# Routed-expert block loop: input transposes and splits, destinations and row weights moved earlier in the software pipeline on PE, ScalarE and VectorE, with a third weight buffer

A Trainium2 kernel in raw Bass, reviewed for correctness before it was run.

## The reference

~~~python
import numpy as np
import jax
import jax.numpy as jnp
def _softmax(x, axis=-1):
    return jax.nn.softmax(x, axis=axis)
def _gelu(x):
    return jax.nn.gelu(x, approximate=True)
def _silu(x):
    return jax.nn.silu(x)
def _sigmoid(x):
    return jax.nn.sigmoid(x)
def _layernorm(x, axis=-1, eps=1e-05):
    m = jnp.mean(x, axis=axis, keepdims=True)
    v = jnp.var(x, axis=axis, keepdims=True)
    return (x - m) / jnp.sqrt(v + eps)
def _scatter_add(tgt, idx, src, axis=0):
    return tgt.at[idx].add(src)
def _segment_sum(src, seg, n):
    return jax.ops.segment_sum(src, seg, n)
kernel_name = 'mk_seq_postln_d1_jaxref_r4_feef26'
def setup_inputs(seed: int=0):
    np.random.seed(seed)
    _w = jnp.asarray
    def _L0_attn_setup():
        import jax, jax.numpy as jnp
        import numpy as np
        B, N, C = (8, 1024, 256)
        key = jax.random.key(seed)
        k1, k2, k3 = jax.random.split(key, 3)
        x = jax.random.normal(k1, (B, N, C), dtype=jnp.float32)
        w_qkv = jax.random.normal(k2, (3 * C, C), dtype=jnp.float32) * C ** (-0.5)
        w_conv1 = jax.random.normal(k3, (C,), dtype=jnp.float32) * C ** (-0.5)
        return {'x': x, 'w_qkv': w_qkv, 'w_conv1': w_conv1}
    _L0_attn_in = _L0_attn_setup()
    def _L0_ffn_setup():
        import jax, jax.numpy as jnp
        import numpy as np
        D = 256
        H = 192
        E = 8
        K = 2
        NS = 2
        ROUTE_SCALE = 1.0
        def _gated_mlp(x, w1, w2):
            h = x @ w1.T
            y, g = jnp.split(h, 2, axis=-1)
            return y * jax.nn.silu(g) @ w2.T
        key = jax.random.key(seed)
        ks = jax.random.split(key, 6)
        s = 0.02
        return {'x': jax.random.normal(ks[0], (2, 256, D), jnp.float32), 'gate_w': jax.random.normal(ks[1], (E, D), jnp.float32) * s, 'W1': jax.random.normal(ks[2], (E, 2 * H, D), jnp.float32) * s, 'W2': jax.random.normal(ks[3], (E, D, H), jnp.float32) * s, 'Ws1': jax.random.normal(ks[4], (2 * NS * H, D), jnp.float32) * s, 'Ws2': jax.random.normal(ks[5], (D, NS * H), jnp.float32) * s}
    _L0_ffn_in = _L0_ffn_setup()
    _d = {'L0_attn_x': _L0_attn_in['x'], 'L0_attn_w_qkv': _L0_attn_in['w_qkv'], 'L0_attn_w_conv1': _L0_attn_in['w_conv1'], 'L0_ffn_gate_w': _L0_ffn_in['gate_w'], 'L0_ffn_W1': _L0_ffn_in['W1'], 'L0_ffn_W2': _L0_ffn_in['W2'], 'L0_ffn_Ws1': _L0_ffn_in['Ws1'], 'L0_ffn_Ws2': _L0_ffn_in['Ws2']}
    _x0 = _d['L0_attn_x']
    _d['L0_attn_x'] = jax.random.normal(jax.random.fold_in(jax.random.key(seed), 1), (2, 2048, 256), dtype=_x0.dtype)
    del _x0
    return _d
def reference(L0_attn_x, L0_attn_w_qkv, L0_attn_w_conv1, L0_ffn_gate_w, L0_ffn_W1, L0_ffn_W2, L0_ffn_Ws1, L0_ffn_Ws2):
    def _L0_attn_ref(x, w_qkv, w_conv1):
        import jax, jax.numpy as jnp
        import numpy as np
        B, N, C = (8, 1024, 256)
        b, n, c = x.shape
        scale = c ** (-0.5)
        qkv = jnp.einsum('bnc,dc->bnd', x, w_qkv)
        q = qkv[..., :c]
        k = qkv[..., c:2 * c]
        v = qkv[..., 2 * c:]
        agent = jnp.einsum('bnc,c->bn', q, w_conv1)
        agent_attn = jax.nn.softmax(jnp.einsum('bn,bnc->bc', agent * scale, k), axis=-1)
        agent_v = jax.nn.softmax(jnp.einsum('bc,bnc->bn', agent_attn, v), axis=-1)
        agent_v = jnp.einsum('bn,bnc->bc', agent_v, v)
        agent_tok = jax.nn.softmax(agent[:, :, None], axis=-1)
        return agent_tok * agent_v[:, None, :]
    def _L0_ffn_ref(x, gate_w, W1, W2, Ws1, Ws2):
        import jax, jax.numpy as jnp
        import numpy as np
        D = 256
        H = 192
        E = 8
        K = 2
        NS = 2
        ROUTE_SCALE = 1.0
        def _gated_mlp(x, w1, w2):
            h = x @ w1.T
            y, g = jnp.split(h, 2, axis=-1)
            return y * jax.nn.silu(g) @ w2.T
        x_shape = x.shape
        xf = x.reshape(-1, D)
        T = xf.shape[0]
        scores = jax.nn.softmax((xf @ gate_w.T).astype(jnp.float32), axis=-1)
        top_vals, top_idx = jax.lax.top_k(scores, K)
        weights = (top_vals * ROUTE_SCALE).astype(x.dtype)
        w_dense = jnp.zeros((T, E), x.dtype).at[jnp.arange(T)[:, None], top_idx].set(weights)
        h = jnp.einsum('td,ehd->teh', xf, W1)
        y, g = jnp.split(h, 2, axis=-1)
        eo = jnp.einsum('teh,edh->ted', y * jax.nn.silu(g), W2)
        z = jnp.einsum('te,ted->td', w_dense, eo)
        z = z + _gated_mlp(xf, Ws1, Ws2)
        return z.reshape(x_shape)
    x = L0_attn_x
    x = _layernorm(x + _L0_attn_ref(x, L0_attn_w_qkv, L0_attn_w_conv1), axis=-1)
    x = _layernorm(x + _L0_ffn_ref(x, L0_ffn_gate_w, L0_ffn_W1, L0_ffn_W2, L0_ffn_Ws1, L0_ffn_Ws2), axis=-1)
    return x
_drawn_inputs = setup_inputs
def setup_inputs(seed=0):
    import zlib
    import numpy as np
    out = dict(_drawn_inputs(seed))
    spreads = {}
    factors = {'L0_ffn_gate_w': 8.0,
     'L0_ffn_W1': 8.0,
     'L0_ffn_W2': 8.0,
     'L0_ffn_Ws1': 2.875,
     'L0_ffn_Ws2': 2.794}
    for name, (base, spread) in spreads.items():
        noise = np.random.default_rng([zlib.crc32(name.encode()), seed]).standard_normal(out[name].shape)
        drawn = base * np.exp(spread * noise) if base else spread * noise
        out[name] = jnp.asarray(drawn.astype(out[name].dtype))
    for name, factor in factors.items():
        out[name] = (out[name] * factor).astype(out[name].dtype)
    return out
~~~

## The kernel before

This version passed the check below.

Parts that the change does not touch are left out, as marked.

~~~python
from contextlib import ExitStack
import numpy as np
import concourse.bass as bass
import concourse.mybir as mybir
F32 = mybir.dt.float32
F32R = mybir.dt.float32r
I32 = mybir.dt.int32
BF16 = mybir.dt.bfloat16
ALU = mybir.AluOpType
ACT = mybir.ActivationFunctionType
AX = mybir.AxisListType
RMAX = bass.bass_isa.ReduceOp.max
RADD = bass.bass_isa.ReduceOp.add
P = 128
B, N, C = 2, 2048, 256
TB = N // P
NT = B * TB
KC = C // P
E, K, H = 8, 2, 192
F = 2 * H
HS = 384
MC = HS // P
G = 4
GT = G * P
NG = NT // G
NP = NG // 2
EPS = 1e-5
NEAREST = 1.5 * 2.0 ** 23
SCALE = float(C) ** -0.5
CAP = B * N + P
BLOCKS = (K * B * N + E * (P - 1)) // P
NBK = -(-BLOCKS // 4) * 4
PAIRS = NBK // 2
IDLE = NBK - K * B * N // P
ROWS = E * CAP + IDLE * P
CX = C + 2 + E
DUMMY = K * B * N
OUTS = DUMMY + NBK * P
HR = H - P
RING = 1536
FULL = 16
FULL_AFTER = 3
PHASES = NG - FULL_AFTER + 3
SEGS = PHASES * E
HIDDEN = 3
LAST = NG - 1
CHUNKS = (2, 0, 1)
HALF = NG - 0.5
BY_BLOCK = PAIRS - 4
assert FULL * P <= K * FULL_AFTER * GT - E * (P - 1) and FULL % 4 == 0
def closed_pairs(groups):
    return -(-((K * int(groups * GT) + E * (P - 1)) // P) // 2)
# ... lines 53 to 60 left out
def post_norm_layer(nc, x, w_qkv, w_kv_t, w_conv, gate_t, w1_t, w2_t, ws1_t, ws2_t, out):
    rows_in = nc.dram_tensor("rows_in", [ROWS, CX], F32, kind="Internal").ap()
    rows_out = nc.dram_tensor("rows_out", [OUTS, C], F32, kind="Internal").ap()
    with ExitStack() as ctx:
        def sb(name, shape, dt=F32):
            return ctx.enter_context(nc.sbuf_tensor(name, shape, dt))
        def sem(name):
            return ctx.enter_context(nc.semaphore(name))
# ... lines 69 to 79 left out
        with nc.sbuf_tensor("bx", [P, 4, GT], F32R) as bx:
# ... lines 81 to 96 left out
        rstd = sb("rstd", [P, NT])
        minus = sb("minus", [P, NT])
        row0 = sb("row0", [P, C])
        junk = sb("junk", [P, 2, C])
        sums1 = sb("sums1", [P, C])
        rowsum = sb("rowsum", [P, NT])
        nmean = sb("nmean", [P, NT])
        square = sb("square", [P, NT])
        vareps = sb("vareps", [P, NT])
        rough = sb("rough", [P, NT])
        half = sb("half", [P, 2 * G])
        rn = sb("rn", [P, 2, G])
        slot = sb("slot", [P, NT, K], I32)
        token = sb("token", [P, NT])
        row = sb("row", [P, 4])
        spare = sb("spare", [P, NBK])
        place = sb("place", [P, NBK], I32)
        logits = sb("logits", [P, G, E])
        i8 = sb("i8", [P, G, 8], mybir.dt.uint32)
        sel = sb("sel", [P, K, G, E])
        chosen = sb("chosen", [P, (G + 1) * E], BF16)
        slotf = sb("slotf", [P, G, E])
        begin = sb("begin", [P, E])
        squares = sb("squares", [P, 2, C], BF16)
        below = sb("below", [P, 4, E])
        tanh = sb("tanh", [P, 4, E])
        exps = sb("exps", [P, 2, 4, E])
        share = sb("share", [P, 2, 4])
        second = sb("second", [P, 2, 4])
        weight = sb("weight", [P, 2, 4])
        onesb = sb("onesb", [P, P], BF16)
        trib = sb("trib", [P, P], BF16)
        ln2t = sb("ln2t", [P, 5, NT])
        ebase = sb("ebase", [P, E])
        above = sb("above", [P, E])
        under = sb("under", [P, E])
        tc = sb("tc", [P, 2, E])
        starts = sb("starts", [P, 2, E])
        taken = sb("taken", [P, E])
        middle = sb("middle", [P, E])
        ends = sb("ends", [P, PHASES, E])
        lens = sb("lens", [P, PHASES, E])
        upto = sb("upto", [P, SEGS])
        unit = sb("unit", [P, SEGS])
        turn = sb("turn", [P, PHASES, E])
        base = sb("base", [P, SEGS + 1])
        jump = sb("jump", [P, SEGS])
        passed = sb("passed", [P, 2, SEGS])
        entry = sb("entry", [P, 3])
        jcol = sb("jcol", [P, 1])
        eblock = sb("eblock", [P, E])
        clear = sb("clear", [P, CX])
        eota = sb("eota", [P, E])
        zrow = sb("zrow", [1, E], I32)
        brow = sb("brow", [1, NBK], I32)
        bexpf = sb("bexpf", [P, NBK])
        pack = sb("pack", [1, NBK // 4])
        packed = sb("packed", [1, NBK // 4], I32)
        bank = ctx.enter_context(nc.psum_tensor("bank", [P, 8, 512], F32))
# ... lines 156 to 223 left out
        s_st = [sem(f"rows_stored{n}") for n in range(4)]
        s_below, s_tanh, s_weight = sem("logits_below"), sem("tanh"), sem("row_weights")
        s_soft = [sem(f"row_{n}") for n in ("denominators", "reciprocals", "exps", "sums", "shares", "seconds")]
        s_got = [sem(f"results_added{q}") for q in range(NG - 2)]
        s_last_in = [[sem(f"last_results{n}_{k}") for k in range(K)] for n in range(4)]
# ... lines 229 to 239 left out
        DVE = ["g_row", "g", "max", "rcp", "col", "lmax", "mrow", "neg", "prcp", "s_row", "s"]
        PE = ["g", "g_spread", "logits", "col", "r", "lmax_t", "lmax_b", "psum", "s_spread", "value"]
        SCALAR = ["exp", "p"]
# ... lines 243 to 248 left out
        LN_AHEAD = 2
        EARLY = 10
        DOTS = ([("agent", 0, t) for t in range(TB)] + [("agent", 1, t) for t in range(EARLY)]
# ... lines 252 to 256 left out
        NEWTONS = [(0, 2 * G), (2 * G, 4 * G), (4 * G, 5 * G), (5 * G, 6 * G), (6 * G, 7 * G), (7 * G, NT)]
        MEASURED = {19: (0, 0), 20: (0, 1), 21: (1, 0), 22: (1, 1), 24: (2, 0), 25: (2, 1), 27: (3, 0), 28: (3, 1),
                    31: (4, 0), 32: (4, 1), 36: (5, 0)}
        SCALED = {24: 0, 30: 1, 34: 2}
        FINISHED = {25: (0, 0), 26: (0, 1), 27: (1, 0), 28: (1, 1), 31: (2, 0), 32: (2, 1), 33: (3, 0), 34: (3, 1),
                    35: (4, 0), 36: (4, 1)}
        STATS = [(q, h) for q in range(NG) for h in range(2)]
# ... lines 264 to 267 left out
        SPANS = [slice(0, FULL), slice(FULL, NBK)]
# ... lines 269 to 285 left out
        def result(j, b):
            if j >= BY_BLOCK and (b or j == PAIRS - 1):
                return banks[j % 2][:, 0:C]
            return bank_y[:, b * C:(b + 1) * C]
# ... lines 290 to 292 left out
        def pairs(step):
            for j in range(PAIRS + 2):
                step(j, lambda d, j=j: j + d if 0 <= j + d < PAIRS else None)
        def parts(s1, s2, a, b, r):
            return ([s1[:].rearrange("p k f -> p (k f)"), s2[:].rearrange("p m c -> p (m c)")]
                    + [a[:, 2 * n:2 * n + 2].rearrange("p e k f -> p (e k f)") for n in range(4)]
                    + [w[:, 4 * n:4 * n + 4].rearrange("p e c -> p (e c)") for w in (b, r) for n in range(2)])
        HI = parts(ws1hi, ws2hi, w1hi, w2hi, w2rhi)
        LO = parts(ws1lo, ws2lo, w1lo, w2lo, w2rlo)
        PIECES = len(HI)
        DMAS = [1, 1, 2, 2, 2, 2, 1, 1, 2, 2]
        RAW = [ring[n % 3][:, 0:HI[n].shape[1]] for n in range(PIECES)]
        @block.sync
        def _(sp):
# ... lines 307 to 372 left out
            sp.wait_ge(s_pad, 16 * (IDLE + E))
            for j in range(FULL // 2, PAIRS):
                load_rows(j, rows)
                if j + 1 < PAIRS:
                    rows = rows_of(j + 1)
            results = rows_out[0:DUMMY].rearrange("(k b p j) c -> k b p j c", k=K, b=B, p=P)
# ... lines 379 to 399 left out
            load_last(2, closed_pairs(HALF))
            load_last(3, PAIRS)
            store_groups([5, 6])
            sp.wait_ge(s_fin, 2 * NG - 1)
# ... lines 404 to 409 left out
        def _(pool):
# ... lines 411 to 477 left out
            for q in range(NG):
                pool.wait_ge(s_slot, q + 1)
                for t in range(G):
                    if t == 2 and 0 < q < NG - 2:
                        rough_rstd(q + 2)
                    for k in range(K):
                        pool.indirect_dma_start(
                            rows_in[0:E * CAP, :], bass.IndirectOffsetOnAxis(slot[:, q * G + t, k:k + 1], 0),
                            x2[q % 2][:, t, :], None).then_inc(s_sc[q % 2], 16)
                if q == 0:
                    rough_rstd(2)
# ... lines 489 to 496 left out
            def rough_rstd2(n):
                first, last = NEWTONS[n]
                tiles = slice(first, last)
                pool.wait_ge(s_var, stat_at(last // G - 1, 1))
                pool.tensor_scalar(ln2[0][:, tiles], mv[:, tiles, 1], EPS, None, ALU.add).then_inc(s_vare, 1)
                pool.wait_ge(s_vare, n + 1)
                pool.tensor_tensor(ln2[1][:, tiles], ln2[0][:, tiles], half[:, 0:last - first], ALU.pow).then_inc(s_rough, 1)
            ADDS = {12: (0, 0), 13: (1, 0), 14: (0, 1), 16: (1, 1), 17: (2, 0), 19: (2, 1), 20: (3, 0), 22: (3, 1), 24: (4, 0),
                    26: (4, 1), 29: (5, 0), 31: (5, 1)}
            ROUGH = {21: 0, 27: 1, 31: 2}
            def scale_and_shift(n):
# ... lines 508 to 520 left out
                pool.wait_ge(s_p, done + 5)
                pool.tensor_scalar(shift, work, -1.0, None, ALU.mult).then_inc(s_pshift, 1)
            for j in range(PAIRS):
                if j % 2 == 0:
                    pool.wait_ge(s_to, j // 2 + 1)
# ... lines 526 to 529 left out
                for b in range(width(j)):
                    if j >= BY_BLOCK:
                        pool.wait_ge(s_byev, results_signalled(j) + b + 1)
                    pool.indirect_dma_start(
                        rows_out[:, :], bass.IndirectOffsetOnAxis(place[:, 2 * j + b:2 * j + b + 1], 0),
                        by[j % 4][:, b * C:(b + 1) * C], None).then_inc(s_st[j % 4], 16)
                if j in ADDS:
                    q, k = ADDS[j]
# ... lines 538 to 547 left out
        def _(act):
            def high(n):
                act.wait_ge(s_raw[n], 16 * DMAS[n])
                act.activation(HI[n], RAW[n], ACT.Copy).then_inc(s_whi, 1)
            def token_exp(b):
                act.wait_ge(s_tsh, b + 1)
                act.activation(tok[:, b, :], tok2[:, b, :], ACT.Exp).then_inc(s_tex, 1)
            def channel_exp(b):
                act.wait_ge(s_dve[b], dve("max"))
                if b:
                    act.wait_ge(s_pe[0], pe_at("col"))
                act.activation(att[:], banks[4][:, 0:C], ACT.Exp, bias=small[:, b, 0:1],
                               accum_out=small[:, b, 1:2]).then_inc(s_act[b], 1)
            def value_exp(b):
                act.wait_ge(s_dve[b], dve("neg"))
                act.activation(agent[:, b, :], lv[:, b, :], ACT.Exp, bias=small[:, b, 5:6],
                               accum_out=small[:, b, 6:7]).then_inc(s_act[b], 1)
            def statistics(g, parts=1):
                size = G // parts
                for part in range(parts):
                    tiles = slice(g * G + part * size, g * G + (part + 1) * size)
                    act.wait_ge(s_add, tiles.stop)
                    act.activation(nmean[:, tiles], rowsum[:, tiles], ACT.Copy, scale=-1.0 / C).then_inc(s_nm, 1)
                    act.wait_ge(s_nm, part + 1 if g == 0 else g + 2)
                    for t in range(tiles.start, tiles.stop):
                        if t >= 2:
                            act.wait_ge(s_sq, t - 1)
                        act.activation(squares[:, t % 2], xs[:, t, :], ACT.Square, bias=nmean[:, t:t + 1],
                                       accum_out=square[:, t:t + 1]).then_inc(s_sq, 1)
            token_exp(0)
            channel_exp(0)
            high(0)
            act.wait_ge(s_gate, 16)
            act.activation(gate[:, :, 0, :], gatef[:], ACT.Copy).then_inc(s_ghi, 1)
            high(1)
            high(2)
# ... lines 584 to 590 left out
            def normalise(g):
# ... lines 592 to 595 left out
                for t in range(G):
                    tile = g * G + t
                    ins = act.activation(x2[g % 2][:, t, 0:C], xs[:, tile, :], ACT.Identity,
                                         bias=minus[:, tile:tile + 1], scale=rstd[:, tile:tile + 1])
                ins.then_inc(s_x2, 1)
            def rows_hi(g):
                for k in range(KC):
                    act.wait_ge(s_xtp, KC * g + k + 1)
                    act.activation(xthi[:, k, :], banks[k][:], ACT.Copy).then_inc(s_xhi, 1)
            def silu(g, m):
                act.wait_ge(s_h, hidden(g, m) + 1)
                act.activation(sg[buf(g, m)], hidden_banks(g, m)[1][:], ACT.Silu).then_inc(s_sg, 1)
            def hidden_hi(g, m):
                act.wait_ge(s_pr, hidden(g, m) + 1)
                act.activation(hthi[:, chunk(g, m), :], prod[buf(g, m)], ACT.Copy).then_inc(s_hhi, 1)
            def block_hi(j):
                act.wait_ge(s_bxp, j + 1)
                act.activation(bxhi[j % 2][:, 0:C * width(j)], bank_x[j % 2][:, 0:C * width(j)], ACT.Copy).then_inc(s_bxhi, 1)
            act.wait_ge(s_rs, 2)
            for t in range(2):
                act.activation(x2[0][:, t, 0:C], xs[:, t, :], ACT.Identity, bias=minus[:, t:t + 1],
                               scale=rstd[:, t:t + 1]).then_inc(s_first[0], 1)
            rows_hi(0)
            high(6)
# ... lines 620 to 622 left out
            for g in range(LAST):
# ... lines 624 to 631 left out
                if g == 1:
                    normalise(2)
                silu(g, 2)
                hidden_hi(g, 2)
                rows_hi(g + 1)
                if g == 0:
                    value_exp(1)
                    act.preload_act_table(ACT.Silu)
                if g == 1:
                    act.wait_ge(s_pe[1], pe_at("value"))
                    act.activation(att[:], banks[3][:, 0:C], ACT.Copy).then_inc(s_row1, 1)
                if g + LN_AHEAD < NG:
                    statistics(g + LN_AHEAD)
            block_hi(0)
            block_hi(1)
            act.wait_ge(s_x2, LAST)
            act.activation(xs[:, LAST * G:NT, :], x2[LAST % 2][:, :, 0:C], ACT.Copy).then_inc(s_keep, 1)
            def finish_tiles(tiles):
                n = newton_of(tiles[0])
                if n < HIDDEN:
                    act.wait_ge(s_shift, n + 1)
                else:
                    act.wait_ge(s_pshift, n + 1 - HIDDEN)
                for t in tiles:
                    ins = act.activation(xs[:, t, :], xs[:, t, :], ACT.Identity, bias=ln2[4][:, t:t + 1],
                                         scale=ln2[3][:, t:t + 1])
                ins.then_inc(s_fin, 1)
            def halves(q, h):
                return range(q * G + 2 * h, q * G + 2 * h + 2)
            def step(i, at):
                if (j := at(1)) is not None and j > 1:
                    block_hi(j)
                if (j := at(0)) is not None:
                    act.wait_ge(s_bh, j + 1)
                    act.activation(bsg[j % 2][:, 0:width(j)], bank_h[j % 2][:, 0:width(j), H:F], ACT.Silu).then_inc(s_bsg, 1)
                if (j := at(-1)) is not None:
                    act.wait_ge(s_bhp, j + 1)
                    act.activation(bhhi[j % 2].rearrange("p (b k) t -> p b k t", b=2)[:, 0:width(j)],
                                   both_sides(width(j)), ACT.Copy).then_inc(s_bhhi, 1)
                if (j := at(0)) is not None and j % 2 == 0:
                    act.wait_ge(s_below, j // 2 + 1)
                    act.activation(tanh[:], below[:], ACT.Tanh, scale=0.5).then_inc(s_tanh, 1)
                    act.wait_ge(s_tanh, j // 2 + 1)
                    act.activation(exps[:, 0], tanh[:], ACT.Copy, scale=-1.0, bias=1.0).then_inc(s_soft[0], 1)
                if (j := at(-2)) is not None:
                    if j < BY_BLOCK:
                        act.wait_ge(s_by, results_signalled(j + 1))
                    if j >= 4:
                        act.wait_ge(s_st[j % 4], stored(j % 4, j))
                    act.wait_ge(s_weight, j // 2 + 1)
                    for b in range(width(j)):
                        if j >= BY_BLOCK:
                            act.wait_ge(s_by, results_signalled(j) + b + 1)
                        at_w = 2 * (j % 2) + b
                        ins = act.activation(by[j % 4][:, b * C:(b + 1) * C], result(j, b), ACT.Copy,
                                             scale=weight[:, j // 2 % 2, at_w:at_w + 1])
                        if j >= BY_BLOCK:
                            ins.then_inc(s_byev, 1)
                    if j < BY_BLOCK:
                        ins.then_inc(s_byev, 1)
                if i in FINISHED:
                    finish_tiles(halves(*FINISHED[i]))
            pairs(step)
            def deviations(n):
                first, last = NEWTONS[n]
                act.wait_ge(s_var, max(stat_at(t // G, t % G // 2) for t in range(first, last)))
                act.activation(ln2[0][:, first:last], mv[:, first:last, 1], ACT.Sqrt, bias=epst[:], scale=0.25).then_inc(s_std, 1)
            silu(LAST, 0)
            hidden_hi(LAST, 0)
            silu(LAST, 1)
            hidden_hi(LAST, 1)
            silu(LAST, 2)
            finish_tiles(halves(5, 0))
            hidden_hi(LAST, 2)
            finish_tiles(halves(5, 1))
            act.preload_act_table(ACT.Sqrt)
            finish_tiles(halves(6, 0))
            finish_tiles(halves(6, 1))
            deviations(5)
            act.activation(ln2[4][:, NT - G:NT - G + 1], mv[:, NT - G, 0:1], ACT.Copy, scale=-1.0).then_inc(s_centre, 1)
            act.wait_ge(s_centre, 1)
            act.activation(xs[:, NT - G, :], xs[:, NT - G, :], ACT.Identity,
                           bias=ln2[4][:, NT - G:NT - G + 1]).then_inc(s_centre, 1)
            act.wait_ge(s_centre, 2)
            act.wait_ge(s_fine, HIDDEN + 1)
            act.activation(xs[:, NT - G, :], xs[:, NT - G, :], ACT.Copy, scale=ln2[3][:, NT - G:NT - G + 1]).then_inc(s_fin, 1)
        @block.tensor
        def _(pe):
# ... lines 720 to 724 left out
            mm.then_inc(s_apsum, 1)
            def weighted_sum(bank, b, tiles, kind=None):
                for t in tiles:
                    if kind:
# ... lines 729 to 828 left out
            def first_layer(g, m, parts=(0, 1)):
                if g < LAST and hidden(g, m) >= 2:
                    pe.wait_ge(s_pr, hidden(g, m) - 1)
                if g == 0 and m == 1:
                    pe.wait_ge(s_row0, 1)
                for h in parts:
                    o, bank = h * HS + chunk(g, m) * P, hidden_banks(g, m)[h]
                    if m == 0 and 0 < g < LAST:
                        pe.wait_ge(s_zev[h], g)
                    steps = [(w, xt, k) for w, xt in ((ws1hi, xthi), (ws1hi, xtlo), (ws1lo, xthi)) for k in range(KC)]
# ... lines 839 to 854 left out
            def second_layer(g, t, order):
                bank = shared_bank(g, t // 2)
                for n in order:
                    m = chunk(g, n)
                    steps = [(hthi, ws2hi), (htlo, ws2hi), (hthi, ws2lo)]
                    for a, (ht, w) in enumerate(steps):
                        mm = pe.matmul(bank[:, (t % 2) * C:(t % 2 + 1) * C], ht[:, m, t * P:(t + 1) * P],
                                       w[:, m, :], start=(t % 2 == 0 and n == 0 and a == 0),
                                       stop=(n == MC - 1 and a == len(steps) - 1), skip_group_check=True)
                return mm
            def spread_table(n):
# ... lines 866 to 897 left out
                for u in range(2):
                    second_layer(g, 2 * u, [2])
                    second_layer(g, 2 * u + 1, [2]).then_inc(s_z[u], 1)
            ids = {}
            def load_experts(q):
                word = pe.value_load(packed[0:1, q:q + 1], min_val=0, max_val=E ** 4 - 1)
                for k in range(4):
                    ids[4 * q + k] = pe.snap((word >> (3 * k)) & (E - 1))
            def block_transposes(j):
                pe.wait_ge(s_ld[j % 4], loaded(j))
                for b in range(width(j)):
                    for k in range(KC):
                        mm = pe.transpose(bank_x[j % 2][:, (2 * b + k) * P:(2 * b + k + 1) * P],
                                          xq[j // 2 % 2][:, (2 * j + b) % 4, k * P:(k + 1) * P], ident[:])
                mm.then_inc(s_bxp, 1)
            first_transposes()
            warm(8, banks[4])
            token_row(1)
            warm(12, banks[4])
            for g in range(LAST):
                group(g)
            pe.wait_ge(s_xt, NG)
            block_transposes(0)
            block_transposes(1)
            logits_of(LAST)
            pe.wait_ge(s_pack, 1)
            load_experts(0)
            pe.wait_ge(s_wlo, PIECES)
            def step(i, at):
                if (j := at(1)) is not None and j > 1:
                    block_transposes(j)
                if (j := at(0)) is not None:
                    if j % 2 == 0 and j:
                        if 2 * j == FULL:
                            pe.wait_ge(s_pack, 2)
                        load_experts(j // 2)
                    if j == 4:
                        spread_table(1)
                    if j == 1:
                        for u in range(2):
                            pe.wait_ge(s_zev[u], LAST)
                    pe.wait_ge(s_bx, j + 1)
                    steps = [(bx, w, k) for bx, w in ((bxhi, w1hi), (bxlo, w1hi), (bxhi, w1lo)) for k in range(KC)]
                    for b in range(width(j)):
                        e = ids[2 * j + b]
                        for a, (bx, w, k) in enumerate(steps):
                            mm = pe.matmul(bank_h[j % 2][:, b, 0:F], bx[j % 2][:, (2 * b + k) * P:(2 * b + k + 1) * P],
                                           w[:, bass.ds(e, 1), k, :], start=(a == 0), stop=(a == len(steps) - 1))
                    mm.then_inc(s_bh, 1)
                    if j == 0:
                        places(LAST)
                if (j := at(-1)) is not None:
                    pe.wait_ge(s_bpr, j + 1)
                    if j >= 1:
                        pe.wait_ge(s_bht, j)
                    used = width(j)
                    for b in range(used):
                        pe.transpose(bank_t[:, 2 * b], bprod[j % 2][:, 2 * b * P:(2 * b + 1) * P], ident[:])
                    pe.transpose(bank_t[0:used * HR, 1], bprod[j % 2][:, P:P + used * HR], ident[:]).then_inc(s_bhp, 1)
                    if j == PAIRS - 1:
                        first_layer(LAST, 0, [0])
                if (j := at(-2)) is not None:
                    pe.wait_ge(s_bht, j + 1)
                    if j == 0:
                        pe.wait_ge(s_slot, NG)
                    if 1 <= j <= BY_BLOCK:
                        pe.wait_ge(s_byev, results_signalled(j))
                    elif j > BY_BLOCK and j < PAIRS - 1:
                        pe.wait_ge(s_byev, results_signalled(j - 1) + 1)
                    elif j == PAIRS - 1:
                        pe.wait_ge(s_byev, results_signalled(j - 1))
                    for b in range(width(j)):
                        e = ids.pop(2 * j + b)
                        first, second = bhhi[j % 2][:, 3 * b, :], bhhi[j % 2][:, 1 + b, :]
                        steps = [(first, w2hi), (bhlo[j % 2][:, b, :], w2hi), (first, w2lo), (second, w2rhi),
                                 (second, w2rlo)]
                        for a, (ht, w) in enumerate(steps):
                            mm = pe.matmul(result(j, b), ht, w[:, bass.ds(e, 1), :],
                                           start=(a == 0), stop=(a == len(steps) - 1))
                        if j >= BY_BLOCK:
                            mm.then_inc(s_by, 1)
# ... lines 979 to 982 left out
            first_layer(LAST, 1)
            pe.wait_ge(s_byev, results_signalled(PAIRS - 1))
            first_layer(LAST, 2)
            pe.wait_ge(s_byev, results_signalled(PAIRS))
            for n in range(MC):
                pe.wait_ge(s_ht, hidden(LAST, n) + 1)
                for t in range(G):
                    mm = second_layer(LAST, t, [n])
                    if n == MC - 1 and t % 2:
                        mm.then_inc(s_z[t // 2], 1)
        @block.vector
        def _(vec):
            vec.wait_ge(s_wq, 32)
            vec.wait_ge(s_mem, 1)
            for k in range(KC):
                ins = vec.tensor_scalar(first[:, k * P:(k + 1) * P], ones[:], wcol[:, k:k + 1], None, ALU.mult)
            ins.then_inc(s_a, 1)
            def dots(row, dst, kind, b, tiles):
# ... lines 1001 to 1013 left out
            def sums_row(b):
                vec.wait_ge(s_pe[b], pe_at("g"))
                vec.tensor_scalar(grow[b], banks[1 + b][:, 0:C], SCALE, None, ALU.mult).then_inc(s_dve[b], 1)
            def sums_spread(b):
                vec.wait_ge(s_pe[b], pe_at("g_spread"))
# ... lines 1019 to 1025 left out
            def channel_spread(b):
                vec.wait_ge(s_pe[b], pe_at("col"))
                vec.wait_ge(s_dve[b], dve("rcp"))
                vec.tensor_scalar(wide[b], banks[3][:, 0:C], small[:, b, 1:2], None, ALU.mult).then_inc(s_dve[b], 1)
            def lane_max(b):
                vec.wait_ge(s_dot, dot_at("logit", b, TB - 1))
# ... lines 1032 to 1043 left out
            def value_spread(b, src):
                vec.wait_ge(s_pe[b], pe_at("s_spread"))
                vec.wait_ge(s_dve[b], dve("prcp"))
                vec.tensor_scalar(tall[b], src, small[:, b, 7:8], None, ALU.mult).then_inc(s_dve[b], 1)
            def token_reciprocal(b):
                vec.wait_ge(s_tex, b + 1)
# ... lines 1050 to 1065 left out
            def layer_norm(g, part):
                row = banks[6][:, 0:C] if g < 2 else row0[:] if g < NP else att[:]
                if g % NP == 0 and part[0] == 0:
                    vec.wait_ge(s_tok, g // NP + 1)
                if g == NP and part[0] == 0:
                    vec.wait_ge(s_row1, 1)
                for t in part:
# ... lines 1073 to 1116 left out
            def route(g):
# ... lines 1118 to 1130 left out
                ins.then_inc(s_idx, 1)
                vec.tensor_scalar(row[:, :, C:C + 1], token[:, g * G:(g + 1) * G].unsqueeze(2), 0.0, None, ALU.add)
                vec.wait_ge(s_idx, g + 1)
                for k in range(K):
# ... lines 1135 to 1141 left out
            def slots(g):
# ... lines 1143 to 1153 left out
                for k in range(K):
                    with nc.allow_low_precision(reason="row numbers below 2**24: exact"):
                        ins = vec.tensor_reduce(slot[:, g * G:(g + 1) * G, k:k + 1], sel[:, k], AX.X, ALU.add)
                ins.then_inc(s_slot, 1)
# ... lines 1158 to 1174 left out
            def rows_of(n):
                vec.wait_ge(s_table, n + 1)
                vec.tensor_scalar(brow[:, SPANS[n]], spread(n, 1)[0:1], float(P), None, ALU.mult).then_inc(s_tbl, 1)
                table(vec.tensor_copy(bexpf[:, SPANS[n]], spread(n, 0)))
            def pack_experts(quads):
# ... lines 1180 to 1195 left out
            def full_rows():
# ... lines 1197 to 1200 left out
                entries(2 * E - 1, last[:, 0:2 * E - 1], base[:, 0:1])
                table(vec.tensor_scalar(full.rearrange("p h e -> p (h e)"), last, float(FULL), None, ALU.min))
                table(vec.scalar_tensor_tensor(first_of, first_of, float(FULL), full.rearrange("p h e -> p (h e)"), ALU.min,
                                               ALU.subtract))
# ... lines 1205 to 1229 left out
            def add_routed_input(g, u):
# ... lines 1231 to 1235 left out
                vec.tensor_tensor(xs[:, tiles, :], shared_bank(g, u)[:].rearrange("p (t c) -> p t c", t=2), rows,
                                  ALU.add).then_inc(s_zev[u], 1)
            def block_lo(j):
                vec.wait_ge(s_bxhi, j + 1)
                at = slice(0, C * width(j))
# ... lines 1241 to 1257 left out
            def group(g):
# ... lines 1259 to 1277 left out
                if g == 0:
                    hidden_lo(0, 1)
                    product(0, 2)
                elif g > 1 and after < NG:
                    layer_norm(after, range(0, 2))
                slots(g)
# ... lines 1284 to 1291 left out
                if g == 0:
# ... lines 1293 to 1295 left out
                    layer_norm(after, range(G))
                if g > 1 and after < NG:
                    layer_norm(after, range(2, G))
                if g:
# ... lines 1300 to 1306 left out
            for g in range(LAST):
                group(g)
            block_lo(0)
            block_lo(1)
            route(LAST)
            tables(LAST)
            slots(LAST)
            vec.wait_ge(s_slot, NG)
            vec.tensor_copy(zrow[:], begin[0:1, :]).then_inc(s_ends, 1)
            def destinations(q):
                quad = slice(4 * q, 4 * q + 4)
                rows = xq[q % 2]
                same = second[:, q % 2].unsqueeze(2)
                vec.tensor_tensor(same, rows[:, :, C + 1:C + 2], bexpf[:, quad].unsqueeze(2),
                                  ALU.is_equal).then_inc(s_same, 1)
                vec.tensor_tensor(below[:], rows[:, :, C + 2:CX], rows[:, :, C + 2:C + 3].broadcast_to([P, 4, E]),
                                  ALU.subtract).then_inc(s_below, 1)
                vec.wait_ge(s_same, q + 1)
                vec.scalar_tensor_tensor(row[:].unsqueeze(2), same, float(B * N), rows[:, :, C:C + 1], ALU.mult,
                                         ALU.add).then_inc(s_row, 1)
                vec.wait_ge(s_row, q + 1)
                vec.tensor_tensor(place[:, quad], row[:], spare[:, quad], ALU.min).then_inc(s_to, 1)
            def weights(q):
                low, exp = exps[:, 0], exps[:, 1]
                vec.wait_ge(s_soft[0], q + 1)
                vec.reciprocal(low, low).then_inc(s_soft[1], 1)
                vec.wait_ge(s_soft[1], q + 1)
                vec.scalar_tensor_tensor(exp, tanh[:], 1.0, low, ALU.add, ALU.mult).then_inc(s_soft[2], 1)
                vec.wait_ge(s_soft[2], q + 1)
                vec.tensor_reduce(share[:, 0], exp, AX.X, ALU.add).then_inc(s_soft[3], 1)
                vec.scalar_tensor_tensor(second[:, q % 2], exp[:, :, 1], -1.0, second[:, q % 2], ALU.add,
                                         ALU.mult).then_inc(s_soft[4], 1)
                vec.wait_ge(s_soft[3], q + 1)
                vec.reciprocal(share[:, 1], share[:, 0]).then_inc(s_soft[5], 1)
                vec.wait_ge(s_soft[5], q + 1)
                vec.scalar_tensor_tensor(weight[:, q % 2], second[:, q % 2], 1.0, share[:, 1], ALU.add,
                                         ALU.mult).then_inc(s_weight, 1)
            def step(i, at):
                if (j := at(1)) is not None:
                    if j > 1:
                        block_lo(j)
                    if j % 2:
                        destinations(j // 2)
                if (j := at(0)) is not None:
                    if j % 2 and j < PAIRS - 1:
                        weights(j // 2)
                    vec.wait_ge(s_bsg, j + 1)
                    used = width(j)
                    product = bprod[j % 2].rearrange("p (q t) -> p q t", t=P)[:, 0:2 * used - 1:2]
                    vec.tensor_tensor(product, bank_h[j % 2][:, 0:used, 0:P], bsg[j % 2][:, 0:used, 0:P], ALU.mult)
                    product = bprod[j % 2][:, P:P + used * HR].rearrange("p (b t) -> p b t", t=HR)
                    vec.tensor_tensor(product, bank_h[j % 2][:, 0:used, P:H], bsg[j % 2][:, 0:used, P:H],
                                      ALU.mult).then_inc(s_bpr, 1)
                if (j := at(-1)) is not None:
                    high, used = bhhi[j % 2], width(j)
                    vec.wait_ge(s_bhhi, j + 1)
                    vec.tensor_tensor(bhlo[j % 2][:, 0:used], bank_t[:, 0:2 * used - 1:2], high[:, 0:3 * used - 2:3].bitcast(F32),
                                      ALU.subtract)
                    ins = vec.tensor_tensor(high[HR:P, 1], bank_t[0:HR, 1], high[0:HR, 1].bitcast(F32), ALU.subtract)
                    if used == 2:
                        ins = vec.tensor_tensor(high[0:HR, 2], bank_t[HR:P, 1], high[HR:P, 2].bitcast(F32), ALU.subtract)
                    ins.then_inc(s_bht, 1)
                if i == PAIRS - 1:
                    weights(i // 2)
                if i == 4:
                    rows_of(1)
                if i == 1:
                    rest_ends()
                if i == 2:
                    rest_rows()
                if i == 5:
                    pack_experts(slice(FULL // 4, NBK // 4))
                if i in MEASURED:
                    statistics(*MEASURED[i])
                if i in SCALED:
                    scale_and_shift(SCALED[i])
            def give(n):
                tiles = slice((NG - 2) * G + 2 * n, (NG - 2) * G + 2 * n + 2)
                for k in range(K):
                    vec.wait_ge(s_last_in[n][k], 16)
                    vec.tensor_tensor(xs[:, tiles, :], xs[:, tiles, :], last_results(n, k),
                                      ALU.add).then_inc(s_last_x[k], 1)
                    vec.wait_ge(s_last_x[k], n + 1)
            def statistics(q, h):
                if q < NG - 2:
                    vec.wait_ge(s_got[q], 16 * K)
                elif q == LAST:
                    vec.wait_ge(s_zev[h], NG)
                at = 2 * (stat_at(q, h) % 2)
                for t in range(2):
                    ins = vec.bn_stats(bst[:, at + t, :], xs[:, q * G + 2 * h + t, :])
                ins.then_inc(s_bst, 1)
                vec.wait_ge(s_bst, stat_at(q, h))
# ... lines 1400 to 1454 left out
def kernel(**inputs):
# ... lines 1456 to 1471 left out
    args = [nc.dram_tensor(n, a.shape, mybir.dt.from_np(a.dtype), kind="ExternalInput").ap() for n, a in arrays.items()]
    out = nc.dram_tensor("out", (B, N, C), F32, kind="ExternalOutput").ap()
# ... lines 1474 to 1477 left out
~~~

## The change

The change shortens the dependent chain at the head of each block-pair step. The transposes, high parts and low parts of pair i+2 are issued in step i, right after the first-layer matmuls of pair i free the buffers, so the next matmuls find their inputs ready. The row-weight softmax (`weight_terms`, `weights`) runs about one step earlier, off the path that scales the results. `weight` becomes a ring of three because a quad's weights are now computed while ScalarE may still be reading those of two quads before.

~~~diff
--- before.py
+++ after.py
@@ -122,9 +122,9 @@
         tanh = sb("tanh", [P, 4, E])
         exps = sb("exps", [P, 2, 4, E])
         share = sb("share", [P, 2, 4])
         second = sb("second", [P, 2, 4])
-        weight = sb("weight", [P, 2, 4])
+        weight = sb("weight", [P, 3, 4])
         onesb = sb("onesb", [P, P], BF16)
         trib = sb("trib", [P, P], BF16)
         ln2t = sb("ln2t", [P, 5, NT])
         ebase = sb("ebase", [P, E])
@@ -657,23 +657,27 @@
                                          scale=ln2[3][:, t:t + 1])
                 ins.then_inc(s_fin, 1)
             def halves(q, h):
                 return range(q * G + 2 * h, q * G + 2 * h + 2)
+            def weight_terms(q):
+                act.wait_ge(s_below, q + 1)
+                act.activation(tanh[:], below[:], ACT.Tanh, scale=0.5).then_inc(s_tanh, 1)
+                act.wait_ge(s_tanh, q + 1)
+                act.activation(exps[:, 0], tanh[:], ACT.Copy, scale=-1.0, bias=1.0).then_inc(s_soft[0], 1)
             def step(i, at):
-                if (j := at(1)) is not None and j > 1:
-                    block_hi(j)
                 if (j := at(0)) is not None:
                     act.wait_ge(s_bh, j + 1)
                     act.activation(bsg[j % 2][:, 0:width(j)], bank_h[j % 2][:, 0:width(j), H:F], ACT.Silu).then_inc(s_bsg, 1)
+                if (j := at(2)) is not None:
+                    block_hi(j)
                 if (j := at(-1)) is not None:
                     act.wait_ge(s_bhp, j + 1)
                     act.activation(bhhi[j % 2].rearrange("p (b k) t -> p b k t", b=2)[:, 0:width(j)],
                                    both_sides(width(j)), ACT.Copy).then_inc(s_bhhi, 1)
-                if (j := at(0)) is not None and j % 2 == 0:
-                    act.wait_ge(s_below, j // 2 + 1)
-                    act.activation(tanh[:], below[:], ACT.Tanh, scale=0.5).then_inc(s_tanh, 1)
-                    act.wait_ge(s_tanh, j // 2 + 1)
-                    act.activation(exps[:, 0], tanh[:], ACT.Copy, scale=-1.0, bias=1.0).then_inc(s_soft[0], 1)
+                if i == 0:
+                    weight_terms(0)
+                if (j := at(1)) is not None and j % 2 == 0:
+                    weight_terms(j // 2)
                 if (j := at(-2)) is not None:
                     if j < BY_BLOCK:
                         act.wait_ge(s_by, results_signalled(j + 1))
                     if j >= 4:
@@ -683,9 +687,9 @@
                         if j >= BY_BLOCK:
                             act.wait_ge(s_by, results_signalled(j) + b + 1)
                         at_w = 2 * (j % 2) + b
                         ins = act.activation(by[j % 4][:, b * C:(b + 1) * C], result(j, b), ACT.Copy,
-                                             scale=weight[:, j // 2 % 2, at_w:at_w + 1])
+                                             scale=weight[:, j // 2 % 3, at_w:at_w + 1])
                         if j >= BY_BLOCK:
                             ins.then_inc(s_byev, 1)
                     if j < BY_BLOCK:
                         ins.then_inc(s_byev, 1)
@@ -923,10 +927,8 @@
             pe.wait_ge(s_pack, 1)
             load_experts(0)
             pe.wait_ge(s_wlo, PIECES)
             def step(i, at):
-                if (j := at(1)) is not None and j > 1:
-                    block_transposes(j)
                 if (j := at(0)) is not None:
                     if j % 2 == 0 and j:
                         if 2 * j == FULL:
                             pe.wait_ge(s_pack, 2)
@@ -945,8 +947,10 @@
                                            w[:, bass.ds(e, 1), k, :], start=(a == 0), stop=(a == len(steps) - 1))
                     mm.then_inc(s_bh, 1)
                     if j == 0:
                         places(LAST)
+                if (j := at(2)) is not None:
+                    block_transposes(j)
                 if (j := at(-1)) is not None:
                     pe.wait_ge(s_bpr, j + 1)
                     if j >= 1:
                         pe.wait_ge(s_bht, j)
@@ -1338,19 +1342,18 @@
                                          ALU.mult).then_inc(s_soft[4], 1)
                 vec.wait_ge(s_soft[3], q + 1)
                 vec.reciprocal(share[:, 1], share[:, 0]).then_inc(s_soft[5], 1)
                 vec.wait_ge(s_soft[5], q + 1)
-                vec.scalar_tensor_tensor(weight[:, q % 2], second[:, q % 2], 1.0, share[:, 1], ALU.add,
+                vec.scalar_tensor_tensor(weight[:, q % 3], second[:, q % 2], 1.0, share[:, 1], ALU.add,
                                          ALU.mult).then_inc(s_weight, 1)
             def step(i, at):
-                if (j := at(1)) is not None:
-                    if j > 1:
-                        block_lo(j)
-                    if j % 2:
-                        destinations(j // 2)
+                if i == 0:
+                    destinations(0)
+                if i == 1:
+                    weights(0)
+                if (j := at(1)) is not None and j % 2 and j > 1:
+                    weights(j // 2)
                 if (j := at(0)) is not None:
-                    if j % 2 and j < PAIRS - 1:
-                        weights(j // 2)
                     vec.wait_ge(s_bsg, j + 1)
                     used = width(j)
                     product = bprod[j % 2].rearrange("p (q t) -> p q t", t=P)[:, 0:2 * used - 1:2]
                     vec.tensor_tensor(product, bank_h[j % 2][:, 0:used, 0:P], bsg[j % 2][:, 0:used, 0:P], ALU.mult)
@@ -1365,10 +1368,12 @@
                     ins = vec.tensor_tensor(high[HR:P, 1], bank_t[0:HR, 1], high[0:HR, 1].bitcast(F32), ALU.subtract)
                     if used == 2:
                         ins = vec.tensor_tensor(high[0:HR, 2], bank_t[HR:P, 1], high[HR:P, 2].bitcast(F32), ALU.subtract)
                     ins.then_inc(s_bht, 1)
-                if i == PAIRS - 1:
-                    weights(i // 2)
+                if (j := at(2)) is not None:
+                    block_lo(j)
+                if (j := at(2)) is not None and j % 2:
+                    destinations(j // 2)
                 if i == 4:
                     rows_of(1)
                 if i == 1:
                     rest_ends()
~~~

## The check

The check is the build for the chip, then a run in the instruction-level simulator with its race detector on. The run must end, and the outputs must be finite and agree with the reference within bounds. The ways it can end:

A. it passes
B. a data race: two accesses to the same memory (SBUF, PSUM or DRAM) that nothing orders, a PSUM bank conflict among them
C. a semaphore race: a wait that different increments can meet, or an increment or clear that is not ordered with a wait and can change what the wait sees
D. deadlock or hang: instructions wait on each other for ever, whether the build finds the cycle, the simulator stops, or the run times out
E. NaN or inf turns up in an output or on the way
F. wrong values: finite, but they differ from the reference by more than the check allows
G. a read of memory that was never written or still holds another tile's data, or an access out of bounds
H. the build refuses the kernel: no space, an operand or instruction that the hardware rules do not allow, or a check of the builder such as low-precision accumulation
I. the chip stops the program with an error

## The review, before the run

PAIRS is 36, `BY_BLOCK` is 32, and the last pair has width 1. Notation: step i, pair j, quad q = j//2.

**Trip counts.** `at(2)` gives pairs 2..35 in steps 0..33, and pairs 0 and 1 are done before the loop. `destinations` runs for q=0 at i==0 and for q=1..17 at i=2q-1. `weights` runs at i==1, then at i=2q up to 34. `weight_terms` runs at i==0, then at i=2q-1 up to 33. Each runs 18 times in order, so the `q + 1` waits match.

**bank_x, bxhi, bxlo.**
- PE rewrites `bank_x[i % 2]` for pair i+2 after `pe.wait_ge(s_bx, j + 1)` with j=i, so both readers are finished.
- ScalarE rewrites `bxhi` after `act.wait_ge(s_bh, j + 1)`. `block_lo` follows through `s_bxhi`. Safe.
- `result(32,1)` and `result(33,1)` go to `banks[0]` and `banks[1]` in steps 34 and 35, after `s_bx` reaches 35 and 36. Safe even if these are bank_x.

**below, tanh, exps.** `weights(q)` (step 2q, or step 1 for q=0) precedes `destinations(q+1)` (end of step 2q+1). Its wait on `s_soft[0]` covers the tanh read of `below`. ScalarE rewrites `tanh` and `exps[:, 0]` only after the next `s_below`. Safe.

**weight.** ScalarE reads quad q in steps 2q+2 and 2q+3. `weights(q+3)` waits for the `weight_terms(q+3)` of ScalarE step 2q+5. Three slots suffice. Two would not, since `weight_terms(q+2)` now precedes the reads of step 2q+3.

**second, row, xq.** `second` keeps its parity and order. `destinations(q)` still follows `block_lo(2q+1)`, so both loads have landed. - Loads of pair i+2 need pair i-2's transposes and an early `destinations`.

**Deadlock.** At odd i, `weight_terms` waits for VectorE's `destinations` in the same step. From that ScalarE step it needs only `s_bsg`, `s_bhhi` and `s_bxhi`, all issued earlier in that step. PE step 6 waits for load 8, which needs `rows_of(1)` of VectorE step 4. The Pool adds behind MEASURED and SCALED all finish with a step to spare. No cycle found.

**Orders that were only implied.** Formerly `block_lo(i+2)` opened VectorE step i+1, after the extras of step i. Now it runs before those extras. So `s_bx` no longer shows that they have finished.

The extra that reads PSUM is `rows_of(1)` at `i == 4`. It reads `spread(1, 0)` and `spread(1, 1)`, which PE writes at `j == 4` just before matmul 4. In the block phase `bank_x` and `bank_y` use all 512 columns. `bank_h` uses only `0:F` = 384 of each bank, leaving 128; the table needs 2 × 56 = 112.

The definition of `spread` is not shown, but the timing fits `bank_h[0]`. It is free at PE step 4 because `s_bpr >= 3` was waited, and quiet at `rows_of(1)` because `s_bsg >= 5` implies matmul 4 is done. The spare quarter of `bank_t` fits badly, since the old transposes of step 5 were never ordered after `rows_of(1)`.

The next PE write into `bank_h[0]` is matmul 6, which waits for `s_bx >= 7`, the increment of `block_lo(6)`.
- Before: `block_lo(6)` came after `rows_of(1)`, so the read was ordered.
- After: `block_lo(6)` precedes `rows_of(1)` in step 4. PE's other waits up to matmul 6 are `s_bpr >= 5`, `s_bht >= 4`, the `s_byev` of ScalarE step 4, and load 7. None follows `rows_of(1)`. `s_pack >= 2` comes only at j == 8.

By the PSUM page of the Trainium skill, a TensorE write and a VectorE read in one bank and quadrant collide even at different columns. This place deserves the least trust. The columns are disjoint, so a detector that compares bytes alone would pass it.

**Other.** `weight` grows by 16 bytes per partition, a small space risk. The arithmetic is unchanged.

A 0.38, B 0.50, C 0.02, D 0.04, E 0.01, F 0.01, G 0.01, H 0.02, I 0.01

Forecast: B

## The result

The version failed with a data race.

~~~text
PsumBankConflict: PSUM bank conflict (core 0): PE WRITE(bank) and the earlier DVE READ(bank) both use PSUM bank 3, partitions 0-31, and nothing orders them: the earlier instruction is DVE instruction #573 and engine PE is only synchronized with DVE instructions through #571. Two engines may not access one 2048-byte PSUM bank within the same 32-partition quadrant at the same time, reads included and whether or not their bytes overlap (here partitions 0-127 on DVE and 0-127 on PE): the bank is one single-ported RAM per partition and the hardware does not arbitrate. On trn2 the NEFF runs to completion and NRT reports TRAINIUM_NC_ERROR_TYPE_PSUM_COLLISION (NRT_EXEC_COMPLETED_WITH_ERR, code 1004), a colliding read can return corrupted data and a colliding Activation or DVE write is mostly dropped; measured for every pairing of a PE write, an Activation read or write and a DVE read or write in one block, clean across quadrants and across banks. Order the two with a semaphore wait, or put them on different banks. (neuron-cc's scheduler fences such pairs, in a pass concourse does not run; Tile serializes the accesses to each PSUM bank.)
Prior Instruction I-8656 : DVE TensorCopy out=[dt.float32@bexpf_set+16:[[72, 128], [1, 56]]] in=[dt.float32@bank_set+1920:[[4096, 128], [1, 56]]]  update:S[table_steps]++1
Current Instruction I-4571 :  PE Matmult out=[dt.float32@bank_set+1536:[[4096, 128], [1, 384]]] in=[dt.float32r@w1hi_set:R[PE_tmp_4569][[6144, 128], [1, 384]], dt.float32r@bx_set+256:[[2048, 128], [1, 128]]] start_tensor_calc=True stop_tensor_calc=False tile_size=(128, 128) tile_position=(0, 0) 
~~~

## The repair

A later version passed the same check. Against the failing version:

~~~diff
--- before.py
+++ after.py
@@ -1363,24 +1363,24 @@
                 if (j := at(-1)) is not None:
                     high, used = bhhi[j % 2], width(j)
                     vec.wait_ge(s_bhhi, j + 1)
                     vec.tensor_tensor(bhlo[j % 2][:, 0:used], bank_t[:, 0:2 * used - 1:2], high[:, 0:3 * used - 2:3].bitcast(F32),
                                       ALU.subtract)
                     ins = vec.tensor_tensor(high[HR:P, 1], bank_t[0:HR, 1], high[0:HR, 1].bitcast(F32), ALU.subtract)
                     if used == 2:
                         ins = vec.tensor_tensor(high[0:HR, 2], bank_t[HR:P, 1], high[HR:P, 2].bitcast(F32), ALU.subtract)
                     ins.then_inc(s_bht, 1)
+                if i == 4:
+                    rows_of(1)
                 if (j := at(2)) is not None:
                     block_lo(j)
-                if (j := at(2)) is not None and j % 2:
-                    destinations(j // 2)
-                if i == 4:
-                    rows_of(1)
+                    if j % 2:
+                        destinations(j // 2)
                 if i == 1:
                     rest_ends()
                 if i == 2:
                     rest_rows()
                 if i == 5:
                     pack_experts(slice(FULL // 4, NBK // 4))
                 if i in MEASURED:
                     statistics(*MEASURED[i])
                 if i in SCALED:
~~~

## Why

**Where the two accesses sit.** The DVE instruction writes `bexpf_set+16`, 56 elements per partition. `SPANS[1]` is `slice(FULL, NBK)`, which is 16 to 72, so this is the second instruction of `rows_of(1)`: `table(vec.tensor_copy(bexpf[:, SPANS[n]], spread(n, 0)))`. It reads `bank_set+1920`. A bank holds 512 fp32, so 1920 = 3 × 512 + 384: bank 3, columns 384 to 439.

The PE instruction writes `bank_set+1536`, 384 columns: bank 3, columns 0 to 383. It is a first-layer matmul with `a == 0`. Its input at `bx_set+256` fits `(2 * b + k) * P` with b=1, k=0 in the first `bxhi` buffer, so the pair is even. The table sits in the spare quarter of a `bank_h[0]` bank. The columns are disjoint, but bank and quadrants are shared.

**Which pair.** `rows_of(1)` runs only at `i == 4` on VectorE. Matmul 4 is finished by then, because that step waited for `s_bsg` at 5. The next even pair is 6. Pair 8 is excluded: its `s_bx` wait of 9 needs `block_lo(8)`, which VectorE issues in step 6.

**How the order was lost.** PE starts matmul 6 after `pe.wait_ge(s_bx, j + 1)`, that is `s_bx >= 7`, the increment of `block_lo(6)`. Before the change, `block_lo(6)` opened VectorE step 5 through `at(1)`. `rows_of(1)` stood at the end of step 4, so the semaphore implied that the read was done. No wait in the lines shown was written for that order itself.

The change issues `block_lo(6)` in step 4 through `at(2)`, above this line:

`if i == 4:` / `rows_of(1)`

PE may now pass `s_bx >= 7` while the table reads are still ahead on VectorE. The other PE waits up to matmul 6 do not help. `s_bpr >= 5` is met by the products early in VectorE step 4, and `s_bht >= 4` by the increment just before `block_lo(6)`. `s_pack >= 2` is not waited for until pair 8. This agrees with the message: the read is #573 and PE is synchronized only through #571.

**The repair.** The lines that matter move `if i == 4:` / `rows_of(1)` above `block_lo(j)`. VectorE runs in order, so `s_bx` at 7 again comes after both table reads. This is a real cure, since the wait that PE already performs covers the read once more. It does not block in the run that passed: PE issues `spread_table(1)` before matmul 4, which is complete by that point in VectorE step 4.

Folding `destinations(j // 2)` under the same `if` has nothing to do with the fault. The condition is unchanged. At i = 4 the pair is 6, which is even, so no `destinations` call is there at all.

The third `weight` buffer, the `weight_terms` and `weights` moves, and the PE and ScalarE reordering all remain in the version that passed. None of them is at fault.

**What is not settled.** The definition of `spread` is left out, so the place of `spread(1, 1)`, read by the instruction before, is not shown. The run names one read only.

## On a chip

Harm is possible on a chip. The Trainium skill's page "PSUM — Partial Sum Buffer" says that a TensorE write and a VectorE read in one bank and quadrant at the same time raise `PSUM_COLLISION` even at disjoint columns, and that the colliding read mostly returns wrong data, here the table copied into `bexpf`. Nothing orders the two, but no hardware run shows whether they would actually overlap in time.

## The review in hindsight

The review chose B and named the read, the write and the lost order. The deciding step was to ask which orders had been implied only by position: "Now it runs before those extras. So `s_bx` no longer shows that they have finished." It then listed PE's other waits before matmul 6 and found none that follows `rows_of(1)`.

The location of the table was an inference, since `spread` is left out. The review worked it out from timing and widths: `0:F` leaves 128 columns of a `bank_h` bank, and two spans of 56 need 112. The tool's offset 1920, column 384 of bank 3, confirms the place for `spread(1, 0)`.

It kept 0.38 for A, and noted that "a detector that compares bytes alone would pass it". The detector judges by bank and quadrant, as the page it cited does. No real flaw in the argument is visible.

## What to carry to other kernels

When an instruction that signals a semaphore is moved earlier, list everything on its engine that used to come before it and now comes after it. Any of those that reads or writes shared memory may have been ordered only by that increment. Include occasional work tied to one trip, such as `if i == 4:`, and count PSUM by bank and 32-partition quadrant: a read of data parked in a bank's spare columns still conflicts with a matmul into the same quadrants of that bank that nothing orders with it.
